# A change to a kernel

A Trainium2 kernel in Tile. Each change is traced through the code before it is run; then its result is given, and at the end why.

## The inputs

From the reference program:

~~~python
kernel_name = 'mk_flamingo_gated_d2_seqx_r2_5f9576'
~~~

The reference program's inputs, by name, type and shape:

~~~text
x: float32 [8, 100, 512]
ctx_1024: float32 [8, 722, 512]
mask_BxS2_ik0: int32 [8, 722]
g_xattn: float32 [2]
g_ffn: float32 [2]
L0_xattn_Wq: float32 [512, 512]
L0_xattn_bq: float32 [512]
L0_xattn_Wk: float32 [512, 512]
L0_xattn_bk: float32 [512]
L0_xattn_Wv: float32 [512, 512]
L0_xattn_bv: float32 [512]
L0_ffn_w1_w: float32 [2048, 512]
L0_ffn_w1_s: float32 [2048]
L0_ffn_w2_w: float32 [2048, 512]
L0_ffn_w2_s: float32 [2048]
L0_ffn_h1_w: float32 [2048, 2048]
L0_ffn_h1_s: float32 [2048]
L0_ffn_h2_w: float32 [2048, 2048]
L0_ffn_h2_s: float32 [2048]
L0_ffn_w3_w: float32 [512, 2048]
L0_ffn_w3_s: float32 [512]
L1_xattn_Wq: float32 [512, 512]
L1_xattn_bq: float32 [512]
L1_xattn_Wk: float32 [512, 512]
L1_xattn_bk: float32 [512]
L1_xattn_Wv: float32 [512, 512]
L1_xattn_bv: float32 [512]
L1_xattn_Wo: float32 [512, 512]
L1_xattn_bo: float32 [512]
L1_ffn_w_gate: float32 [2048, 512]
L1_ffn_w_up: float32 [2048, 512]
L1_ffn_w_down: float32 [512, 2048]
~~~

## The kernel

This version passes the check below. Parts that the changes do not touch are left out, as marked.

~~~python
import math
from contextlib import ExitStack
import concourse.bass as bass
import concourse.tile as tile
from concourse import mybir
from concourse._compat import with_exitstack
from concourse.masks import make_identity
F32 = mybir.dt.float32
F32R = mybir.dt.float32r
BF16 = mybir.dt.bfloat16
FP8 = mybir.dt.float8e4
I32 = mybir.dt.int32
U16 = mybir.dt.uint16
AF = mybir.ActivationFunctionType
ALU = mybir.AluOpType
AX = mybir.AxisListType
PSUM = bass.MemoryType.PSUM
ET = mybir.EngineType
ORDERED = {ET.PE, ET.DVE, ET.Activation, ET.Pool, ET.SP}
B, S, D = 8, 100, 512
SK = 722
H, W = 16, 32
T = B * S
P = 128
KC = D // P
HID = 2048
HC = HID // P
HALF = SK // 2
NK = 6
PARTS = ([(0, 384), (384, 338)], [(0, 362), (362, 360)])
SPLIT_PARTS = [(0, 242), (242, 240), (482, 240)]
KEYS = (
# ... lines 33 to 35 left out
TH, BH = T // 2, B // 2
EPS = 1e-5
MASK_C = 10000.0
MAGIC = 12582912.0
LOWEST = -3.0e38
HIGH = 1.0 - 2.0**-13
LEAP = 4096.0
BY_TANH = range(B - 3)
MM = 1.0 / 600
def flow(tc: tile.TileContext, a: dict, out: bass.AP, verdict):
    nc = tc.nc
    short = verdict is not None
    top = ExitStack()
    top.enter_context(tc.manual_schedule(engines=ORDERED))
    def pool(es, name, bufs=1, side="left", **kw):
        name = name if short else name + "_all"
        return es.enter_context(
            tc.tile_pool(name=name, bufs=bufs, side=side, reuse_waits="tile", **kw)
        )
    const = pool(top, "const")
    small = pool(top, "small", 4)
    rows = pool(top, "rows", 2)
    kv_even = pool(top, "kv_even")
    wts = pool(top, "wts")
    xts = pool(top, "xts")
    ps_sc = pool(top, "ps_sc", 4, space=PSUM)
    ps_p = pool(top, "ps_p", 2, space=PSUM)
    ps_t = pool(top, "ps_t", 2, space=PSUM)
    rooms = {}
    def load(name, shape, tag, home=const, src=None):
        t = home.tile(shape, F32, tag=tag, name=tag)
        nc.sync.dma_start(t, a[name] if src is None else src)
        return t
    def room(shape, name, dtype=F32):
        return wts.tile(shape, dtype, tag="w", name=name, bufs=3)
    def more_room(shape, name, dtype=F32):
        return rooms["more"].tile(shape, dtype, tag="w", name=name)
    def half_room(shape, name, dtype=F32):
        return wts.tile(shape, dtype, tag="half", name=name, bufs=2)
    def weights(src, shape, name):
        t = room(shape, name)
        nc.sync.dma_start(t, src)
        return t
    def in_halves(src, name):
        chunks = []
        for h in range(2):
            t = half_room([P, KC // 2, D], name)
            nc.sync.dma_start(t, src[:, h * KC // 2 : (h + 1) * KC // 2, :])
            chunks += [t[:, c, :] for c in range(KC // 2)]
        return chunks
    def four(tag, dtype=F32):
        return [xts.tile([P, TH], dtype, tag=f"{tag}{c}", name=f"{tag}{c}") for c in range(KC)]
    state = {"fill": iter(()), "owed": 0.0, "pace": 1.0, "spare": iter(())}
    def take(us):
        state["owed"] += us * state["pace"]
        while state["owed"] > 0:
            spent = next(state["fill"], None)
            if spent is None:
                state["owed"] = 0.0
                return
            state["owed"] -= spent
    def refill(made, pace=1.0):
        state["fill"] = made
        state["pace"] = pace
        state["owed"] = 0.0
    mv = const.tile([S, B, 2], F32, tag="mv", name="mv")
    def ln_stats(b):
        st = small.tile([S, 6], F32, tag="st", name="st")
        nc.vector.bn_stats(st, x[:, b, :])
        nc.vector.bn_aggr(mv[:, b, :], st)
    def ln_root(b0, b1, by_scalar=False):
        n = b1 - b0
        v = small.tile([S, n], F32, tag="ln_v", name="ln_v")
        nc.vector.tensor_scalar_add(v, mv[:, b0:b1, 1], EPS)
        r = small.tile([S, n], F32, tag="ln_r", name="ln_r")
        if by_scalar:
            nc.scalar.activation(r, v, AF.Sqrt)
            nc.vector.reciprocal(r, r)
        else:
            nc.gpsimd.tensor_tensor(r, v, root[:, :n], ALU.pow)
        return v, r
    def ln_rstd(v, r):
        n = v.shape[1]
        u = small.tile([S, n], F32, tag="ln_u", name="ln_u")
        nc.vector.tensor_mul(u, r, r)
        nc.vector.tensor_mul(u, u, v)
        nc.vector.tensor_scalar(u, u, -0.5, 1.5, ALU.mult, ALU.add)
        rstd = small.tile([S, n], F32, tag="ln_rstd", name="ln_rstd")
        nc.vector.tensor_mul(rstd, r, u)
        return rstd
    def ln_apply(dst, b, rstd):
        nc.vector.tensor_scalar(dst, x[:, b, :], mv[:, b, 0:1], rstd, ALU.subtract, ALU.mult)
    def ln_turned(h, by_scalar):
        rstd = ln_rstd(*ln_root(h * BH, (h + 1) * BH, by_scalar))
        def normal(i):
            xn = rows.tile([S, D], F32, tag="row", name="xn")
            ln_apply(xn, h * BH + i, rstd[:, i : i + 1])
            return xn
        xn = normal(0)
        yield None, None
        for i in range(BH):
            pt = ps_t.tile([P, KC, S], F32, tag="pst", name="ps_xn")
# ... lines 138 to 143 left out
    def load_ctx(i, part, beside=None):
        k0, kn = PARTS[i // B][part]
        t = rooms["ctx"].tile([P, KC, PARTS[0][0][1]], F32, tag="ctxT", name=f"ctxT{i}_{part}")
        if beside is None:
            nc.sync.dma_start(t[:, :, :kn], a["ctxT"][i % B][:, :, k0 : k0 + kn])
        else:
            for c in range(KC):
                nc.sync.dma_start(beside[0][:, c, :], beside[1][:, c, :])
                nc.sync.dma_start(t[:, c, :kn], a["ctxT"][i % B][:, c, k0 : k0 + kn])
        ctx_tiles[i, part] = t
    def split_ctx(i, part, idle=False):
        k0, kn = SPLIT_PARTS[part]
        sets = [
            rooms["ctx"].tile([P, KC, SPLIT_PARTS[0][1]], F32R, tag=t, name=t, bufs=2)
# ... lines 158 to 160 left out
        for half in range(2):
            cs = slice(half * KC // 2, (half + 1) * KC // 2)
            raw = rooms["ctx"].tile([P, KC // 2, SPLIT_PARTS[0][1]], F32, tag="ctx_raw", name="ctx_raw")
# ... lines 164 to 175 left out
        ctx_tiles[i, part] = sets
    def split_weights(src, rooms3, name, by_vector=True):
        raws = []
        for half in range(2):
            raw = half_room([P, KC // 2, D], name)
            nc.sync.dma_start(raw, src[:, half * KC // 2 : (half + 1) * KC // 2, :])
            raws.append(raw)
        sets = []
        yield sets
        halves = [slice(half * KC // 2, (half + 1) * KC // 2) for half in range(2)]
        sets += [home([P, KC, D], f"{name}_{t}", F32R) for home, t in zip(rooms3, "gm")]
        g, m = sets
        for cs, raw in zip(halves, raws):
# ... lines 189 to 217 left out
    def projections(i, wk, wv, bk, more):
        home = rooms["kv_odd"] if i % 2 else kv_even
        layer = i // B
        kT = home.tile([P, KC, SK], F32, tag="kT", name=f"kT{i}")
        v = [home.tile([P, NK, D // 2], F32, tag=f"v{h}", name=f"v{h}_{i}") for h in range(2)]
        if more and not layer:
            load_ctx(i + 1, 0)
        def make_split():
            for part, (k0, kn) in enumerate(SPLIT_PARTS):
# ... lines 227 to 231 left out
                for oc in range(KC):
                    ps = ps_p.tile([P, 512], F32, tag="ps", name="ps_k")
# ... lines 234 to 243 left out
                for half in range(2):
                    cols = slice(half * 256, (half + 1) * 256)
                    for kc, (r0, rn) in enumerate(KEYS[1]):
                        if not k0 <= r0 < k0 + kn:
                            continue
                        ps = ps_p.tile([P, 512], F32, tag="ps", name="ps_v")
# ... lines 250 to 257 left out
        def make():
            for part, (k0, kn) in enumerate(PARTS[layer]):
# ... lines 260 to 266 left out
                for oc, c in order:
                    if c == 0:
                        sums[oc] = home.tile([P, 512], F32, tag=tag, name="ps_k")
# ... lines 270 to 285 left out
                for kc, (r0, rn) in enumerate(KEYS[layer]):
                    if not k0 <= r0 < k0 + kn:
                        continue
                    ps = ps_p.tile([P, 512], F32, tag="ps", name="ps_v")
# ... lines 290 to 304 left out
    def queries(h, wq, bq, xT, dst, by_scalar=False):
# ... lines 306 to 313 left out
        for oc in range(KC):
            ps = ps_t.tile([P, 512], F32, tag="pst", name="ps_q")
# ... lines 316 to 327 left out
    def turned_room():
        return [
            rooms["pT"].tile([P, TH], F32, tag="pT", name="xT", bufs=6) for _ in range(KC)
        ]
    def attention(layer, kv, follow, qT, bias_of, between, beyond, wo, bv, bo, pick):
        gate = tg[:S, layer : layer + 1]
        def scores(b, oc, h, kT, bias, ps, m2):
            cols = slice(h * HALF, (h + 1) * HALF)
            q0 = b % BH * S
            sc = []
            for j in range(4):
                rs = slice(j * W, (j + 1) * W)
                t = ps_sc.tile([P, 512], F32, tag="sc", name="sc")
                nc.tensor.matmul(
                    t[:S, :HALF],
                    qT[b // BH][oc][rs, q0 : q0 + S],
                    kT[rs, oc, cols],
                    start=True,
                    stop=True,
                )
                sc.append(t)
            for j in range(4):
                nc.vector.tensor_tensor_reduce(
                    ps[j][:, cols],
                    sc[j][:S, :HALF],
                    bias[:, cols],
                    1.0,
                    LOWEST,
                    ALU.add,
                    ALU.max,
                    m2[:, j, h : h + 1],
                )
        def exponents(oc, ps, m2, sums):
            negm = small.tile([S, 4], F32, tag="negm", name="negm")
            nc.vector.reduce_max(negm, m2, axis=AX.X, negate=True)
            yield
            for j in range(4):
# ... lines 365 to 372 left out
        def turn(ps, c, vector):
            k0, kn = KEYS[layer][c]
            bank = ps_t.tile([P, 512], F32, tag="pst", name="ps_pT")
            pt = bank[:, : 4 * S].rearrange("p (j s) -> p j s", j=4)
            for j in range(4):
                nc.tensor.transpose(pt[:kn, j, :], ps[j][:, k0 : k0 + kn], ident[:S, :S])
            sb = rooms["pT"].tile([P, 4, S], F32, tag="pT", name="pT", bufs=6)
            if vector and c % 2:
                nc.vector.tensor_copy(sb[:kn], pt[:kn])
            else:
                nc.scalar.copy(sb[:kn], pt[:kn])
            return sb, bank[:, 4 * S : 5 * S]
        def values(oc, v, pT, o, oT):
            for c, (k0, kn) in enumerate(KEYS[layer]):
                for j in range(4):
                    cols = slice((4 * oc % 8 + j) * W, (4 * oc % 8 + j + 1) * W)
                    nc.tensor.matmul(
                        o[j * W : (j + 1) * W, :],
                        v[oc // 2][:kn, c, cols],
                        pT[c][:kn, j, :],
                        start=(c == 0),
                        stop=(c == NK - 1),
                    )
            nc.vector.tensor_copy(oT[:, oc, :], o)
        def finish(b, oT, sums):
            rinv = small.tile([S, H], F32, tag="rinv", name="rinv")
            nc.vector.reciprocal(rinv, sums)
            yield
            if wo is None:
                pt = ps_t.tile([P, 512], F32, tag="pst", name="ps_ob")
# ... lines 403 to 405 left out
                t = rows.tile([S, D], F32, tag="row", name="t")
# ... lines 407 to 409 left out
                    rinv.unsqueeze(2).to_broadcast([S, H, W]),
                    ALU.mult,
                )
                nc.vector.tensor_add(t, t, bv)
            else:
                pr = ps_t.tile([P, 512], F32, tag="pst", name="ps_rT")
                nc.tensor.transpose(pr[:H, :S], rinv, ident[:S, :S])
                yield
                rT = small.tile([H, S], F32, tag="rT", name="rT")
                nc.vector.tensor_copy(rT, pr[:H, :S])
                yield
                pt = ps_t.tile([P, KC, S], F32, tag="pst", name="ps_r")
                for c in range(KC):
                    nc.tensor.matmul(pt[:, c, :], pick[c // 2][:, c % 2, :, :], rT, start=True, stop=True)
                yield
                nc.vector.tensor_mul(oT, oT, pt)
                yield
                ps = ps_t.tile([P, 512], F32, tag="pst", name="ps_wo")
                for c in range(KC):
                    nc.tensor.matmul(
                        ps[:S, :], oT[:, c, :], wo[c], start=(c == 0), stop=(c == KC - 1)
                    )
                yield
                t = rows.tile([S, D], F32, tag="row", name="t")
                nc.vector.tensor_add(t, ps[:S, :], bo)
            yield
            nc.vector.scalar_tensor_tensor(x[:, b, :], t, gate, x[:, b, :], ALU.mult, ALU.add)
            ln_stats(b)
        held = None
        exps = ending = iter(())
        def settle():
            b0, oc0, v0, ps0, oT0, sums0 = held
            vector = layer == 0 or b0 < B - 1
            dealt = (0, 4) if vector else (0, 2, 4)
            got = []
            for c in range(NK):
                got.append(turn(ps0, c, vector))
                take(0.74)
                if c in dealt:
                    next(exps, None)
                next(state["spare"], None)
            values(oc0, v0, [g[0] for g in got], got[NK - 2][1], oT0)
            if oc0 < KC - 1:
                return iter(())
            end = finish(b0, oT0, sums0)
            next(end)
            return end
        nxt = kv
        for b in range(B):
            for _ in state["fill"]:
                pass
            kT, v = nxt[:2]
            nxt = follow(b)
            refill(nxt[2], 0.88 if layer and b < B - 1 else 1.0)
            bias = bias_of(b)
            sums = small.tile([S, H], F32, tag="sums", name="sums")
            if layer:
                oT = xts.tile([P, KC, S], F32, tag=f"xc{2 + b % 2}", name="oT")
            else:
                oT = rooms["oT"].tile([P, KC, S], F32, tag="oT", name="oT")
            for oc in range(KC):
                ps = [rooms["p"].tile([S, SK], F32, tag="p", name="p") for _ in range(4)]
                m2 = small.tile([S, 4, 2], F32, tag="m2", name="m2")
                scores(b, oc, 0, kT, bias, ps, m2)
                for i in range(5):
                    next(exps, None)
                    take(0.66)
                    if i:
                        next(ending, None)
                for _ in exps:
                    pass
                scores(b, oc, 1, kT, bias, ps, m2)
                exps = exponents(oc, ps, m2, sums)
                for _ in range(3):
                    take(0.73)
                    next(ending, None)
                for _ in ending:
                    pass
                next(exps)
                between(b, oc)
                if held is not None:
                    ending = settle()
                held = (b, oc, v, ps, oT, sums)
                beyond(b, oc)
        def last():
            for _ in exps:
                yield
            take(1.5)
            for _ in settle():
                yield
        return last()
    WT = F32R if short else F32
    COST = TH / 2400 * (1 if short else 4) + 0.016
    def block(src, shape, name):
        w = room(shape, name, WT)
        nc.gpsimd.dma_start(w, src)
        return w
    def split(two, cols, src):
        if short:
            nc.scalar.copy(two[0][:, cols], src)
            nc.vector.tensor_sub(two[1][:, cols], src, two[0][:, cols].bitcast(F32))
        else:
            nc.scalar.copy(two[0][:, cols], src)
    HI_LO = (("xa", "xc"), ("xb", "xa")) if short else (("xa",), ("xb",))
    def normalised(h, tags, by_scalar=False):
        xs = list(zip(*[four(t, WT) for t in tags]))
        for cols, pt in ln_turned(h, by_scalar):
            if pt is not None:
                for c in range(KC):
                    split(xs[c], cols, pt[:, c, :])
            yield xs
    def product(acc, w, ins):
        for c, two in enumerate(ins):
            for k, part in enumerate(two):
                nc.tensor.matmul(
                    acc[:, :TH],
                    w[:, c, :],
                    part,
                    start=(c == 0 and k == 0),
                    stop=(c == len(ins) - 1 and k == len(two) - 1),
                )
                if (c, k) < (len(ins) - 1, len(two) - 1):
                    yield COST
    def feed_forward(hf, xs, sets, work, hooks):
        everything = slice(0, TH)
        def parts(home, oc):
            tags = ("hi", "lo") if short else ("hi",)
            return [
                home(oc).tile([P, TH], WT, tag=f"{t}{oc}", name=f"{t}{oc}") for t in tags
            ]
        h = []
        for op in range(HC // 2):
            w = block(a["w12"][op], [P, 2, 2, KC, P], "w12")
            next(work[0], None)
            for j in range(2):
                oc = 2 * op + j
                acc = []
                for m in range(2):
                    acc.append(ps_sc.tile([P, 512], F32, tag="sc", name="ps_h"))
                    yield from product(acc[m], w[:, m, j, :, :], xs)
                    if m == 0:
                        g = homes[1, 0].tile([P, TH], F32, tag="g", name="g", bufs=2)
                        nc.scalar.activation(
                            g, acc[0][:, :TH], AF.Silu, scale=scales["w1_s"][:, oc : oc + 1]
                        )
                        yield COST
# ... lines 556 to 559 left out
                split(two, everything, g)
                h.append(two)
                yield COST
        for layer, m in enumerate(("h1", "h2")):
            outs = []
            for oc in range(HC):
                w = block(a[m + "_w"][oc], [P, HC, P], m)
                acc = ps_sc.tile([P, 512], F32, tag="sc", name="ps_h")
                yield from product(acc, w, h)
                g = homes[1, 0].tile([P, TH], F32, tag="g", name="g", bufs=2)
                nc.scalar.activation(
# ... lines 571 to 573 left out
                split(two, everything, g)
                outs.append(two)
                next(work[1 + layer], None)
                yield COST
            h = outs
            for _ in work[1 + layer]:
                pass
        hooks[0]()
        yT = four("xc")
        acc = [ps_sc.tile([P, 512], F32, tag="sc", name="ps_w3") for _ in range(KC)]
        for q in range(HC // KC):
            w = block(a["w3_w"][q], [P, KC, D], "w3")
            if q == HC // KC - 1:
                hooks[1]()
            for oc in range(KC):
                cols = slice(oc * P, (oc + 1) * P)
                for c in range(KC):
                    for k, part in enumerate(h[q * KC + c]):
# ... lines 592 to 596 left out
                        yield COST
                if q == HC // KC - 1:
                    nc.scalar.activation(
                        yT[oc], acc[oc][:, :TH], AF.Identity, scale=s3g[:, oc : oc + 1]
                    )
        hooks[2]()
        for i in range(BH):
            pt = ps_t.tile([P, 512], F32, tag="pst", name="ps_y")
# ... lines 605 to 613 left out
    def inspections():
        blocks = [a["w12"][i].rearrange("p a b c d -> p (a b c d)") for i in range(HC // 2)]
        blocks += [a[m][i].rearrange("p a b -> p (a b)") for m in ("h1_w", "h2_w") for i in range(HC)]
        blocks += [a["w3_w"][i].rearrange("p a b -> p (a b)") for i in range(HC // KC)]
        n = HID // 2
        blocks = [src[:, h * n : (h + 1) * n] for src in blocks for h in range(2)]
        home = rooms["seen"]
        seen = home.tile([P, n], I32, tag="seen", name="seen")
        part = home.tile([P, n], I32, tag="part", name="part")
        nc.gpsimd.memset(seen, 0)
        def fetch(src):
            w = home.tile([P, n], F32, tag="w_seen", name="w_seen", bufs=2)
            nc.gpsimd.dma_start(w, src)
            return w
# ... lines 628 to 636 left out
        worst = small.tile([P, 1], F32, tag="worst", name="worst")
        nc.vector.reduce_max(worst, seen, axis=AX.X)
        yield
        pt = ps_t.tile([P, 512], F32, tag="pst", name="ps_seen")
        nc.tensor.transpose(pt[:1, :P], worst, ident)
        most = small.tile([1, 1], F32, tag="most", name="most")
# ... lines 643 to 646 left out
    NAMES = ("w_gate", "w_up", "w_down")
    def mean_weights():
        for name in NAMES:
            sums = small.tile([P, 8], F32, tag="w_sums", name="w_sums")
            for i in range(8):
                w = half_room([P, HID // 2], name)
                cols = slice(i % 2 * HID // 2, (i % 2 + 1) * HID // 2)
                nc.sync.dma_start(w, a[name][i // 2][:, cols])
                yield
                nc.scalar.activation(w, w, AF.Abs, accum_out=sums[:, i : i + 1])
            yield
            row = small.tile([P, 1], F32, tag="w_row", name="w_row")
            nc.vector.reduce_sum(row, sums, axis=AX.X)
            yield
            tot = ps_t.tile([P, 512], F32, tag="pst", name="ps_mean")
            nc.tensor.matmul(tot[:, 0:1], ones, row, start=True, stop=True)
            mean = const.tile([P, 1], F32, tag=name + "_m", name=name + "_m")
            nc.vector.tensor_scalar(mean, tot[:, 0:1], 1.0 / (D * HID), 1e-5, ALU.mult, ALU.max)
            inv = const.tile([P, 1], F32, tag=name + "_i", name=name + "_i")
            nc.vector.reciprocal(inv, mean)
            quant[name] = mean, inv
        mg, mu, md = (quant[name][0] for name in NAMES)
        k = [const.tile([P, 1], F32, tag=f"q_k{i}", name=f"q_k{i}") for i in range(5)]
# ... lines 670 to 675 left out
    dram = top.enter_context(
        tc.tile_pool(name="dram" if short else "dram_all", bufs=1, space=bass.MemoryType.DRAM)
    )
    def quantise_weights():
        pieces = [(name, i) for name in NAMES for i in range(8)]
        for name in NAMES:
            quant[name] += (dram.tile([P, 4, HID], FP8, tag=name, name=name + "_dram"),)
        def fetch(name, i):
            w = half_room([P, HID // 2], name)
            cols = slice(i % 2 * HID // 2, (i % 2 + 1) * HID // 2)
            nc.sync.dma_start(w, a[name][i // 2][:, cols])
            return w, cols
        ahead = fetch(*pieces[0])
        yield
        for k, (name, i) in enumerate(pieces):
# ... lines 691 to 695 left out
            t = rows.tile([P, HID // 2], FP8, tag="row", name="w_small")
            nc.vector.tensor_scalar(t, w, 1.0, None, ALU.min, saturate=False)
            nc.sync.dma_start(quant[name][2][:, i // 2, cols], t)
            yield
    def fetch_quantised():
        for name in NAMES:
            t = more_room([P, 4, HID], name + "_q", FP8)
            nc.sync.dma_start(t, quant[name][2])
            quant[name] = quant[name][:2] + (t,)
    factors = const.tile([S, B, 3], F32, tag="factors", name="factors")
    turned_rows, roots = {}, {}
    def token_roots(b0, b1):
        v, r = ln_root(b0, b1)
        for b in range(b0, b1):
            roots[b] = v[:, b - b0 : b - b0 + 1], r[:, b - b0 : b - b0 + 1]
    def quantised_token_rows(b):
        k = quant["k"]
        rstd = ln_rstd(*roots[b])
        yield
        xn = rows.tile([S, D], F32, tag="row", name="xn4")
        ln_apply(xn, b, rstd)
        yield
        am = small.tile([S, 1], F32, tag="q_am", name="q_am")
        nc.vector.reduce_max(am, xn, axis=AX.X, apply_absolute_value=True)
        nc.vector.tensor_scalar_max(am, am, 1e-5)
        yield
        s = small.tile([S, 1], F32, tag="q_s", name="q_s")
        nc.vector.reciprocal(s, am)
        nc.vector.tensor_scalar_mul(s, s, 127.0)
        nc.vector.tensor_scalar(xn, xn, s, MAGIC, ALU.mult, ALU.add)
        yield
        xq = rows.tile([S, D], BF16, tag="xq", name="xq", bufs=1)
        nc.vector.tensor_scalar(xq, xn, MAGIC, 127.0, ALU.subtract, ALU.min)
        yield
        f = factors[:, b, :]
        if b in BY_TANH:
            nc.vector.tensor_mul(f[:, 0:1], am, k[0][:S])
            nc.vector.tensor_scalar(f[:, 1:2], am, am, k[1][:S], ALU.mult, ALU.mult)
        else:
            nc.vector.tensor_mul(f[:, 0:1], am, k[3][:S])
            nc.vector.tensor_mul(f[:, 1:2], am, k[4][:S])
        nc.vector.tensor_scalar_mul(f[:, 2:3], f[:, 1:2], 127.0)
        turned_rows[b] = xq
    def turn_token_rows(b):
        xq = turned_rows[b]
        pt = ps_t.tile([P, 8, S], BF16, tag="pst", name="ps_xq")
        for c in range(KC):
            nc.tensor.transpose(pt[:, c, :], xq[:, c * P : (c + 1) * P], ident_bf[:S, :S])
        if b % 2 == 0:
            turned_rows["pair"] = xts.tile([P, 2, KC, S], BF16, tag=f"xb{b // 2}", name="xqT")
        turned_rows[b] = turned_rows["pair"][:, b % 2]
        nc.scalar.copy(turned_rows[b], pt[:, :KC, :])
    def hidden_rows(b):
        xqT = turned_rows[b]
        h = room([S, HID], "hid")
        m4 = small.tile([S, 4], F32, tag="q_m4", name="q_m4")
        for oc in range(HID // 512):
            cols = slice(oc * 512, (oc + 1) * 512)
            acc = []
            for name, home, tag in (("w_gate", ps_sc, "sc"), ("w_up", ps_p, "ps")):
                ps = home.tile([P, 512], F32, tag=tag, name="ps_gu")
                acc.append(ps)
                for c in range(KC):
                    nc.tensor.matmul(
                        ps[:S, :],
                        xqT[:, c, :],
                        quant[name][2][:, c, cols],
                        start=(c == 0),
                        stop=(c == KC - 1),
                    )
                    if c < KC - 1:
                        yield STEP
                if len(acc) == 1:
                    g = rows.tile([S, 512], F32, tag="row", name="g4")
                    func = AF.Tanh if b in BY_TANH else AF.Silu
                    nc.scalar.activation(g, ps[:S, :], func, scale=factors[:, b, 0:1])
                    yield STEP
            if b in BY_TANH:
                nc.vector.scalar_tensor_tensor(g, g, 1.0, acc[0][:S, :], ALU.add, ALU.mult)
            nc.vector.tensor_mul(h[:, cols], g, acc[1][:S, :])
            nc.vector.reduce_max(
                m4[:, oc : oc + 1], h[:, cols], axis=AX.X, apply_absolute_value=True
            )
            yield STEP
        return h, m4
    STEP = D / 2400 + 0.002
    def quantised_hidden(b, h, m4):
        am = small.tile([S, 1], F32, tag="q_am", name="q_am")
        nc.vector.reduce_max(am, m4, axis=AX.X)
        nc.vector.tensor_scalar(am, am, factors[:, b, 1:2], 1e-5, ALU.mult, ALU.max)
        s = small.tile([S, 1], F32, tag="q_s", name="q_s")
        nc.vector.reciprocal(s, am)
        nc.vector.tensor_mul(s, s, factors[:, b, 2:3])
        fd = small.tile([S, 1], F32, tag="fd", name="fd")
        nc.vector.tensor_mul(fd, am, quant["k"][2][:S])
        hq = rooms["q2"].tile([S, HID], BF16, tag="hq", name="hq", bufs=2)
        engine = nc.gpsimd if b < B - 2 else nc.vector
        engine.tensor_scalar(h, h, s, MAGIC, ALU.mult, ALU.add)
        engine.tensor_scalar(hq, h, -MAGIC, 1.0, ALU.add, ALU.mult)
        return hq, fd
    def down_rows(b, hq, fd):
        hqT = rooms["q2"].tile([P, HC, S], BF16, tag="hqT", name="hqT", bufs=2)
        for q in range(2):
            pt = ps_t.tile([P, 8, S], BF16, tag="pst", name="ps_hq")
            for c in range(8):
                k = q * 8 + c
                nc.tensor.transpose(pt[:, c, :], hq[:, k * P : (k + 1) * P], ident_bf[:S, :S])
            nc.scalar.copy(hqT[:, q * 8 : (q + 1) * 8, :], pt)
            yield 0.5
        ps = ps_p.tile([P, 512], F32, tag="ps", name="ps_down")
        for c in range(HC):
            nc.tensor.matmul(
                ps[:S, :],
                hqT[:, c, :],
                quant["w_down"][2][:, c // KC, (c % KC) * D : (c % KC + 1) * D],
                start=(c == 0),
                stop=(c == HC - 1),
            )
            if c < HC - 1:
                yield STEP
        y = rows.tile([S, D], F32, tag="row", name="y4")
        nc.vector.scalar_tensor_tensor(y, ps[:S, :], fd, x[:, b, :], ALU.mult, ALU.add)
        nc.sync.dma_start(out[b], y)
        yield STEP
    def ffn_quantised():
        held = None
        for b in range(B - 1):
            h, m4 = yield from hidden_rows(b)
            now = quantised_hidden(b, h, m4)
            if held is not None:
                yield from down_rows(b - 1, *held)
            held = now
        yield from down_rows(B - 2, *held)
    left, right = ExitStack(), ExitStack()
    if short:
        rooms["seen"] = pool(left, "seen")
    masks = pool(left, "masks", 2)
    rooms["ctx"] = pool(left, "ctx0", 3)
    rooms["kv_odd"] = pool(right, "kv_odd0", side="right")
    rooms["p"] = pool(right, "p0", 8, side="right")
    rooms["pT"] = pool(right, "pT0", side="right")
    rooms["oT"] = pool(right, "oT0", 2, side="right")
    bk = load("L0_bk", [P, KC], "bk0")
    wk = room([P, KC, D], "wk0")
    load_ctx(0, 0, (wk, a["L0_Wk"]))
    wv = weights(a["L0_Wv"], [P, KC, D], "wv0")
    x = const.tile([S, B, D], F32, tag="x", name="x")
# ... lines 843 to 846 left out
    bq = load("L0_bq", [P, KC], "bq0")
    bv = load(None, [S, D], "brow", const, a["L0_bv"].partition_broadcast(S))
    gates = const.tile([P, 4], F32, tag="gates", name="gates")
    nc.sync.dma_start(gates[:, 0:2], a["g_xattn"].partition_broadcast(P))
    nc.sync.dma_start(gates[:, 2:4], a["g_ffn"].partition_broadcast(P))
    ident = const.tile([P, P], F32, tag="ident", name="ident")
    make_identity(nc, ident)
    ident_bf = const.tile([P, P], BF16, tag="ident_bf", name="ident_bf")
    nc.vector.tensor_copy(ident_bf, ident)
    ones = const.tile([P, P], F32, tag="ones", name="ones")
    nc.vector.memset(ones, 1.0)
    zero = const.tile([S, 1], F32, tag="zero", name="zero")
    nc.vector.memset(zero, 0.0)
    root = const.tile([S, BH], F32, tag="root", name="root")
    nc.vector.memset(root, -0.5)
    tg = const.tile([P, 4], F32, tag="tg", name="tg")
    def mask_bias(b):
        mf = masks.tile([S, SK], F32, tag="mask", name="mask")
# ... lines 865 to 872 left out
        mm = small.tile([S, 1], F32, tag="mask_m", name="mask_m")
# ... lines 874 to 877 left out
    biases = {}
    kv = projections(0, wk, wv, bk, True)
    refill(kv[2])
    qT = [four("xa"), four("xb")]
    for b in range(BH):
        ln_stats(b)
    made = queries(0, wq, bq, turned_room(), qT[0])
    next(made)
    take(19.5)
    for i, _ in enumerate(made):
        take(1.1)
        if i >= BH:
            ln_stats(i)
    made = queries(1, wq, bq, turned_room(), qT[1])
    next(made)
    take(2.2)
    for _ in made:
        take(1.1)
    nc.scalar.activation(tg, gates, AF.Tanh)
    for _ in mask_bias(0):
        pass
    wk1 = weights(a["L1_Wk"], [P, KC, D], "wk1")
    bk1 = load("L1_bk", [P, KC], "bk1")
    later = {}
    def follow0(b):
        if b + 1 < B:
            return projections(b + 1, wk, wv, bk, True)
        later["kv"] = projections(B, wk1, later["wv"], bk1, False)
        return later["kv"]
    entering = iter(())
    def between0(b, oc):
        nonlocal entering
        for _ in range(4 if 4 * (b * KC + oc) < 2 * (HC // 2 + 2 * HC + HC // KC) else 0):
            next(inspected, None)
        if (b, oc) in ((B - 1, KC - 3), (B - 1, KC - 2)):
            next(inspected, None)
        if oc == 1 and b + 1 < B:
            state["spare"] = mask_bias(b + 1)
            next(state["spare"])
        if oc == 2:
            for _ in state["spare"]:
                pass
        if (b, oc) == (B - 2, KC - 1):
            later["wv"] = weights(a["L1_Wv"], [P, KC, D], "wv1")
            entering = normalised(0, HI_LO[0])
    def beyond0(b, oc):
        if (b, oc) >= (B - 2, KC - 1):
            later["xs"] = next(entering)
    ending = attention(0, kv, follow0, qT, lambda b: biases[b], between0, beyond0, None, bv, None, None)
    for _ in inspected:
        pass
    for _ in state["fill"]:
        pass
    left.close()
    scales = {k: load(k, [P, HC], k) for k in ("w1_s", "w2_s", "h1_s", "h2_s")}
    s3g = load(None, [P, KC], "s3", const, a["w3_s"].rearrange("o (c p) -> p (o c)", p=P))
    nc.vector.tensor_scalar_mul(s3g, s3g, tg[:, 2:3])
    homes = {(1, 0): pool(left, "hidden1a")}
    def home_1(oc):
        return homes[1, 2 * oc // HC]
    def home_2(oc):
        return homes[2, 0]
    def nothing(*_):
        pass
    def second_tokens():
        for later["xs"] in normalised(1, HI_LO[1], True):
            yield
    means, quantising = mean_weights(), quantise_weights()
    def beside_first():
        for _ in range(HC // 4):
            for n in range(2):
                for _ in range(1 + n):
                    next(means)
                yield
    def beside_hidden():
        for i in range(HC):
            for _ in range(2 if i % 4 == 3 else 1):
                next(means, None)
            yield
    def beside_second():
        tokens = second_tokens()
        for i in range(HC):
            if i % 3 == 0:
                next(tokens, None)
            next(quantising)
            yield
        for _ in tokens:
            pass
# ... lines 966 to 974 left out
    for _ in ending:
# ... lines 976 to 979 left out
    for _ in state["fill"]:
        pass
    second = {}
    def second_queries():
        wq = in_halves(a["L1_Wq"], "wq1")
        bq = load("L1_bq", [P, KC], "bq1")
        second["bq"] = bq
        second["qT"] = [four("xb")]
        made = queries(0, wq, bq, four("xc"), second["qT"][0], True)
        next(made)
        yield
        yield
        yield from made
    def keys_ahead():
        second["wk"] = split_weights(a["L1_Wk"], [more_room] * 3, "wk1")
        next(second["wk"])
        yield
    def make_room():
        left.close()
        rooms["more"] = pool(left, "more", 3)
        rooms["ctx"] = pool(ctx1, "ctx1")
        for sets in second["wk"]:
            second["wk"] = sets
        split_ctx(B + 1, 0, True)
        second["wv"] = split_weights(a["L1_Wv"], [room] * 3, "wv1", False)
        next(second["wv"])
    def make_values():
        next(second["wv"])
    def make_more_room():
        right.close()
        rooms["kv_odd"] = pool(right, "kv_odd1", side="right")
        rooms["p"] = pool(right, "p1", 8, side="right")
        rooms["pT"] = pool(right, "pT1", side="right")
    def end_values():
        for sets in second["wv"]:
            second["wv"] = sets
    def after(*parts):
        for part in parts:
            yield from part
    ctx1 = ExitStack()
    refill(
        feed_forward(
            1,
            later["xs"],
            (home_2, home_1, home_2),
            (quantising, after(quantising, second_queries()), keys_ahead()),
            [make_room, make_values, make_more_room, end_values],
        )
    )
    for _ in state["fill"]:
        pass
    second["wq"] = in_halves(a["L1_Wq"], "wq1")
    wo = []
    bo = load(None, [S, D], "brow", const, a["L1_bo"].partition_broadcast(S))
    pick = []
    def output_bias():
        for g in range(2):
            t = xts.tile([H, 2, 4, W], F32, tag=f"xc{g}", name="pick")
# ... lines 1038 to 1043 left out
            )
            pick.append(t)
        bv = rows.tile([S, D], F32, tag="row", name="bv1")
        nc.sync.dma_start(bv, a["L1_bv"].partition_broadcast(S))
        wo.extend(in_halves(a["L1_Wo"], "wo1"))
        yield
        pt = ps_t.tile([P, KC, S], F32, tag="pst", name="ps_bvT")
        for c in range(KC):
            nc.tensor.transpose(pt[:, c, :], bv[:, c * P : (c + 1) * P], ident[:S, :S])
        bvr = rooms["pT"].tile([P, KC, S], F32, tag="pT", name="bvr", bufs=6)
        nc.vector.tensor_copy(bvr, pt)
        take(0.7)
        ps = ps_t.tile([P, 512], F32, tag="pst", name="ps_bv")
        for c in range(KC):
            nc.tensor.matmul(
                ps[:S, :], bvr[:, c, :], wo[c], start=(c == 0), stop=(c == KC - 1)
            )
        nc.vector.tensor_add(bo, ps[:S, :], bo)
        yield
    def follow1(b):
        if b + 1 < B:
            return projections(B + b + 1, second["wk"], second["wv"], bk1, b + 2 < B)
        ctx1.close()
        rooms["q2"] = pool(left, "q2")
        return None, None, ffn_quantised()
    outputs = output_bias()
    def between1(b, oc):
        if (b, oc) == (0, 0):
            second["qT"].append(four("xa"))
            for _ in queries(1, second["wq"], second["bq"], turned_room(), second["qT"][1], True):
                take(0.7)
        if b == 0 and oc < 2:
            next(outputs)
        if (b, oc) == (B - 2, KC - 1):
            fetch_quantised()
        if (b, oc) in rooting:
            token_roots(*rooting[b, oc])
        for _ in state["spare"]:
            pass
        if (b, oc) in turning:
            turn_token_rows(turning[b, oc] - 1)
        if (b, oc) in rounding:
            state["spare"] = quantised_token_rows(rounding[b, oc])
    rooting = {(3, 3): (0, 3), (4, 1): (3, 4), (5, 1): (4, 5), (6, 1): (5, 6), (7, 1): (6, 7)}
    rounding = {(4, 0): 0, (4, 2): 1, (5, 0): 2, (5, 2): 3, (6, 0): 4, (6, 2): 5, (7, 2): 6}
    turning = {(4, 2): 1, (5, 0): 2, (5, 2): 3, (6, 0): 4, (6, 2): 5, (7, 0): 6, (7, 3): 7}
    ending = attention(
        1,
        later["kv"],
        follow1,
        second["qT"],
        lambda b: zero.to_broadcast([S, SK]),
        between1,
        nothing,
        wo,
        None,
        bo,
        pick,
    )
    for _ in ending:
        take(1.1)
    token_roots(B - 1, B)
    for _ in quantised_token_rows(B - 1):
        take(0.8)
    turn_token_rows(B - 1)
    take(1.2)
    made = hidden_rows(B - 1)
    while True:
        try:
            next(made)
            take(0.1)
        except StopIteration as end:
            h, m4 = end.value
            break
    hq, fd = quantised_hidden(B - 1, h, m4)
    for _ in state["fill"]:
        pass
    for _ in down_rows(B - 1, hq, fd):
        pass
    for es in (left, right, top):
        es.close()
@with_exitstack
def flamingo_gated(ctx: ExitStack, tc: tile.TileContext, a: dict, out: bass.AP):
    nc = tc.nc
    keep = ctx.enter_context(tc.tile_pool(name="verdict", bufs=1))
    verdict = keep.tile([1, 1], I32, tag="verdict", name="verdict")
    flow(tc, a, out, verdict)
    general = nc.values_load(verdict[0:1, 0:1], min_val=0, max_val=1)
    with tc.If(general == 1):
        flow(tc, a, out, None)
def _layout(i):
    import numpy as np
    def square(w):
        return w.T.reshape(KC, P, D).transpose(1, 0, 2)
    def column(v):
        return v.reshape(-1, P).T
    def row(v):
        return v.reshape(1, -1)
    def paired(w):
        return w.reshape(HC // 2, 2, P, KC, P).transpose(0, 4, 1, 3, 2)
    def hidden(w):
        return w.reshape(HC, P, HC, P).transpose(0, 3, 2, 1)
    def back(w):
        return w.T.reshape(HC // KC, KC, P, D).transpose(0, 2, 1, 3)
    r = {
        "x": i["x"].transpose(1, 0, 2),
        "ctxT": i["ctx_1024"].transpose(0, 2, 1).reshape(B, KC, P, SK).transpose(0, 2, 1, 3),
        "mask": i["mask_BxS2_ik0"],
        "g_xattn": row(i["g_xattn"]),
        "g_ffn": row(i["g_ffn"]),
        "w12": np.stack([paired(i["L0_ffn_w1_w"]), paired(i["L0_ffn_w2_w"])], axis=2),
        "h1_w": hidden(i["L0_ffn_h1_w"]),
        "h2_w": hidden(i["L0_ffn_h2_w"]),
        "w3_w": back(i["L0_ffn_w3_w"]),
        "w3_s": row(i["L0_ffn_w3_s"]),
        "L1_Wo": square(i["L1_xattn_Wo"]),
        "L1_bo": row(i["L1_xattn_bo"]),
        "w_gate": i["L1_ffn_w_gate"].T.reshape(KC, P, HID),
        "w_up": i["L1_ffn_w_up"].T.reshape(KC, P, HID),
        "w_down": back(i["L1_ffn_w_down"]).reshape(HC // KC, P, HID),
    }
    for k in ("w1_s", "w2_s", "h1_s", "h2_s"):
        r[k] = column(i["L0_ffn_" + k])
    for layer in ("L0", "L1"):
# ... lines 1168 to 1170 left out
        r[f"{layer}_bk"] = column(i[f"{layer}_xattn_bk"])
        r[f"{layer}_bv"] = row(i[f"{layer}_xattn_bv"])
    return {k: np.ascontiguousarray(v) for k, v in r.items()}
def kernel(**inputs):
    import concourse.bacc as _bacc
    import numpy as np
    from concourse.bass_utils import run_bass_kernel_spmd as _run
    laid = _layout({k: np.asarray(v) for k, v in inputs.items()})
    nc = _bacc.Bacc("TRN2", target_bir_lowering=False, num_devices=1)
    arrays, args = {}, {}
    for name, v in laid.items():
        arrays[f"in_{name}"] = v
        args[name] = nc.dram_tensor(
            f"in_{name}", v.shape, mybir.dt.from_np(v.dtype), kind="ExternalInput"
        ).ap()
    out = nc.dram_tensor("out_0", (B, S, D), F32, kind="ExternalOutput").ap()
    with tile.TileContext(nc) as tc:
        flamingo_gated(tc, args, out)
    r = _run(nc, [arrays], core_ids=[0])
    return r.results[0]["out_0"]
~~~

## The check

Each version is built for the chip and then run in the instruction-level simulator with its race detector on. The run must end, and the outputs must be finite and agree with the reference within bounds. A version can fail by a data race, a semaphore race, a deadlock, NaN or inf, wrong values, a read of memory that it has not written, or a refusal by the build. The simulator fills memory that was never written with NaN and refuses most reads of bytes that still belong to an earlier tile. Tile gives a tile its slot at its first write; tiles of one tag take their slots in the order in which the code first writes them, while other ready work may be reordered; a deadlock over slots is found when the kernel is built.

## Change 1, to the kernel above

~~~diff
--- before.py
+++ after.py
@@ -86,10 +86,22 @@
     def four(tag, dtype=F32):
         return [xts.tile([P, TH], dtype, tag=f"{tag}{c}", name=f"{tag}{c}") for c in range(KC)]
     state = {"fill": iter(()), "owed": 0.0, "pace": 1.0, "spare": iter(())}
-    def take(us):
+    products = []
+    def next_product():
+        while products:
+            spent = next(products[0], None)
+            if spent is not None:
+                return spent
+            products.pop(0)
+        return None
+    def take(us, product=False):
         state["owed"] += us * state["pace"]
         while state["owed"] > 0:
-            spent = next(state["fill"], None)
+            spent = next_product() if product else None
+            if spent is None:
+                spent = next(state["fill"], None)
+            if spent is None:
+                spent = next_product()
             if spent is None:
                 state["owed"] = 0.0
                 return
@@ -416,7 +428,7 @@
                 nc.tensor.transpose(pr[:H, :S], rinv, ident[:S, :S])
                 yield
                 rT = small.tile([H, S], F32, tag="rT", name="rT")
-                nc.vector.tensor_copy(rT, pr[:H, :S])
+                nc.scalar.copy(rT, pr[:H, :S])
                 yield
                 pt = ps_t.tile([P, KC, S], F32, tag="pst", name="ps_r")
                 for c in range(KC):
@@ -429,10 +441,12 @@
                     nc.tensor.matmul(
                         ps[:S, :], oT[:, c, :], wo[c], start=(c == 0), stop=(c == KC - 1)
                     )
-                yield
+                if b < B - 1:
+                    yield
                 t = rows.tile([S, D], F32, tag="row", name="t")
                 nc.vector.tensor_add(t, ps[:S, :], bo)
-            yield
+            if wo is None or b < B - 1:
+                yield
             nc.vector.scalar_tensor_tensor(x[:, b, :], t, gate, x[:, b, :], ALU.mult, ALU.add)
             ln_stats(b)
         held = None
@@ -473,7 +487,7 @@
                 scores(b, oc, 0, kT, bias, ps, m2)
                 for i in range(5):
                     next(exps, None)
-                    take(0.66)
+                    take(0.66, True)
                     if i:
                         next(ending, None)
                 for _ in exps:
@@ -747,12 +761,15 @@
         nc.scalar.copy(turned_rows[b], pt[:, :KC, :])
     def hidden_rows(b):
         xqT = turned_rows[b]
+        if b == BY_TANH.stop:
+            t = small.tile([S, 1], F32, tag="silu", name="silu")
+            nc.scalar.activation(t, zero, AF.Silu)
         h = room([S, HID], "hid")
         m4 = small.tile([S, 4], F32, tag="q_m4", name="q_m4")
         for oc in range(HID // 512):
             cols = slice(oc * 512, (oc + 1) * 512)
             acc = []
-            for name, home, tag in (("w_gate", ps_sc, "sc"), ("w_up", ps_p, "ps")):
+            for name, home, tag in (("w_gate", ps_sc, "sc"), ("w_up", ps_sc, "sc")):
                 ps = home.tile([P, 512], F32, tag=tag, name="ps_gu")
                 acc.append(ps)
                 for c in range(KC):
@@ -766,7 +783,7 @@
                     if c < KC - 1:
                         yield STEP
                 if len(acc) == 1:
-                    g = rows.tile([S, 512], F32, tag="row", name="g4")
+                    g = rooms["q2"].tile([S, 512], F32, tag="g4", name="g4", bufs=2)
                     func = AF.Tanh if b in BY_TANH else AF.Silu
                     nc.scalar.activation(g, ps[:S, :], func, scale=factors[:, b, 0:1])
                     yield STEP
@@ -793,15 +810,18 @@
         engine.tensor_scalar(h, h, s, MAGIC, ALU.mult, ALU.add)
         engine.tensor_scalar(hq, h, -MAGIC, 1.0, ALU.add, ALU.mult)
         return hq, fd
-    def down_rows(b, hq, fd):
-        hqT = rooms["q2"].tile([P, HC, S], BF16, tag="hqT", name="hqT", bufs=2)
+    def turn_hidden(b, hq):
+        hqT = rooms["q2"].tile([P, HC, S], BF16, tag="hqT", name="hqT", bufs=4)
         for q in range(2):
             pt = ps_t.tile([P, 8, S], BF16, tag="pst", name="ps_hq")
             for c in range(8):
                 k = q * 8 + c
                 nc.tensor.transpose(pt[:, c, :], hq[:, k * P : (k + 1) * P], ident_bf[:S, :S])
             nc.scalar.copy(hqT[:, q * 8 : (q + 1) * 8, :], pt)
+            turned_rows[b, "hidden"] = hqT
             yield 0.5
+    def down_rows(b, fd):
+        hqT = turned_rows[b, "hidden"]
         ps = ps_p.tile([P, 512], F32, tag="ps", name="ps_down")
         for c in range(HC):
             nc.tensor.matmul(
@@ -820,12 +840,18 @@
     def ffn_quantised():
         held = None
         for b in range(B - 1):
-            h, m4 = yield from hidden_rows(b)
-            now = quantised_hidden(b, h, m4)
-            if held is not None:
-                yield from down_rows(b - 1, *held)
-            held = now
-        yield from down_rows(B - 2, *held)
+            made = hidden_rows(b)
+            for k in range(4 * 8):
+                yield next(made)
+                if k == 23 and held is not None:
+                    yield from turn_hidden(b - 1, held[0])
+                    products.append(down_rows(b - 1, held[1]))
+            try:
+                next(made)
+            except StopIteration as end:
+                h, m4 = end.value
+            held = quantised_hidden(b, h, m4)
+        later["rows"] = held
     left, right = ExitStack(), ExitStack()
     if short:
         rooms["seen"] = pool(left, "seen")
@@ -1104,7 +1130,7 @@
         take(1.1)
     token_roots(B - 1, B)
     for _ in quantised_token_rows(B - 1):
-        take(0.8)
+        take(1.0, True)
     turn_token_rows(B - 1)
     take(1.2)
     made = hidden_rows(B - 1)
@@ -1118,7 +1144,19 @@
     hq, fd = quantised_hidden(B - 1, h, m4)
     for _ in state["fill"]:
         pass
-    for _ in down_rows(B - 1, hq, fd):
+    while next_product() is not None:
+        pass
+    hq6, fd6 = later["rows"]
+    for _ in turn_hidden(B - 2, hq6):
+        pass
+    made = down_rows(B - 2, fd6)
+    for _ in range(HC // 2):
+        next(made)
+    for _ in turn_hidden(B - 1, hq):
+        pass
+    for _ in made:
+        pass
+    for _ in down_rows(B - 1, fd):
         pass
     for es in (left, right, top):
         es.close()
~~~

### Trace

1. Hunks in order.
 - `take` and `next_product`: a list `products` of deferred generators. `take(us, True)` advances a product first; otherwise the fill goes first and products are the fallback.
 - `finish`: the `rT` copy moves from the vector to the scalar engine (PSUM to SBUF); for `b == B - 1` in layer 1 two yields go.
 - `attention`: the first five takes of each `oc` become `take(0.66, True)`.
 - `hidden_rows`: a dummy Silu into `small` tag `silu`; the up product moves from `ps_p` to `ps_sc` tag `sc` (4 banks); `g4` moves from `rows` to `q2`, tag `g4`, bufs 2.
 - `turn_hidden` and `down_rows` are split; `hqT` gets bufs 4, passed through `turned_rows[b, "hidden"]`.
 - `ffn_quantised`: row b-1 is turned after k = 23 of row b, and its `down_rows` goes into `products`; the last row goes to `later["rows"]`.
 - Tail: `take(1.0, True)`, drain of the fill, then of products, then rows 6 and 7.

2. `nc.scalar.copy(rT, pr[:H, :S])`: ScalarE may read PSUM and write SBUF, and `pr` is written by the transpose just before. `rT` is read by the `pick` matmuls afterwards. Legal. The removed yields only move emission points; `t` and its reader keep their order.

3. Silu dummy: `zero` is [S, 1] and memset at the start, `t` has no reader. It is emitted once, at b = 5. Closed.

4. PSUM tag `sc`: during attention a hidden row may hold gate and up (2 slots) across `scores`, which writes four tiles. Does that jam? The matmuls for j = 0, 1 take the free slots; the reduce for j = 0 needs only `sc[0]` and frees it for j = 2. All earlier DVE work is already satisfiable. In the tail, `hidden_rows(7)` and the fill's row each hold at most two, total 4. Allocation comes from the free slots, so this closes exactly at four.

5. Tag `g4`, bufs 2: each stream has one live `g` at a time, and two streams run in the tail. Fits. Tag `row`, bufs 2: `xn4` or `t` live plus a `y4` that is written and sent at once. Spare rows finish inside `settle` (six `next` calls for five yields), before `ending` writes `t`. Fits.

6. Is `turned_rows[b, "hidden"]` set before `down_rows` reads it? It is set at q = 0, and the append follows the whole `turn_hidden`. Yes. In the tail, `later["rows"]` is set when the fill ends, and the fill is drained first. Closed.

7. Tag `fd`: `small.tile([S, 1], F32, tag="fd", name="fd")` comes from `pool(top, "small", 4)`, so four slots. `fd(b)` is written in `quantised_hidden(b)` and last read by `scalar_tensor_tensor(y, ps[:S, :], fd, ...)` at the sixteenth step of `down_rows(b)`. That step is now deferred. How many are live at once? This needs the pacing.

8. Costs: STEP = 512/2400 + 0.002 = 0.2153. A hidden row has 32 yields = 6.89. A turn costs 1.0. A product has 16 yields = 3.445. In fill time F: row 0 ends at 6.89 and each later row adds 7.89. `fd1` is written at 14.78, `fd2` 22.67, `fd3` 30.56, `fd4` 38.45, `fd5` 46.34, `fd6` 54.23. Products are appended at 13.06, 20.95, 28.84, 36.73, 44.62, 52.5.

9. The fill is started at b = 7 with pace 1.0. Each `oc` gives 5 x 0.66 = 3.3 (product first), then 3 x 0.73 + 6 x 0.74 = 6.63 (fill).
 - oc 0: no product, F = 9.93.
 - oc 1: after four of five takes F = 13.06; the fifth appends product 0 and steps the fill to 13.27. No product step. F about 19.86.
 - oc 2: 3.3 goes to product 0, about one step short of the end; F about 26.49.
 - oc 3: product 0 ends, product 1 nearly ends; F about 33.1.

10. After the loop, `for _ in ending: take(1.1)` prefers the fill. The remaining `exps` yields number e; the body of `exponents` is partly left out. Then 1.5, six 0.74, and four remaining `finish` yields of 1.1: F = 33.1 + 1.1e + 1.5 + 4.44 + 4.4 = 43.4 + 1.1e. With one yield per j, three of them are spent by `dealt = (0, 2, 4)` and e is 1, so F is about 44.6. `fd4` was written meanwhile with `fd1`, `fd2`, `fd3` live: exactly four, still possible.

11. `quantised_token_rows(7)` has five yields, each `take(1.0, True)`: 5.0 to products. This ends product 1 (0.28 left) and product 2 (3.445), and gives about 1.3 to product 3. Total product time so far is 3.3 + 3.3 + 5.0 = 11.6, while four products need 13.78. Product 3 stays unfinished.

12. `take(1.2)` and 32 times `take(0.1)` go to the fill: F is about 49. `fd5` is written on the way: live `fd3`, `fd4`, `fd5`. `quantised_hidden(7)` then writes `fd7`: live 3, 4, 5, 7, all four slots.

13. Next comes `for _ in state["fill"]: pass`. The fill is in row 6 (49 < 54.2). It turns row 5, appends product 5, and ends with `quantised_hidden(6)`, which writes `fd6`. No product advances in this drain. `fd6` is a fifth live tile. The earliest reader that could free a slot is the `y` instruction of product 3, emitted only in `while next_product() is not None`, later on DVE. `ET.DVE` is in `ORDERED`, so DVE keeps code order: the `fd6` multiply waits for a slot freed by an instruction behind it on the same engine. That is a cycle.

14. Could another e avoid it? With e = 2, F is about 50, the same end. With e of 3 or more, `fd5` at 46.34 would be reached before product 1 gets its last step, with `fd1` to `fd4` live: the same cycle earlier. Rounding of owed time is a step or two, against ten missing steps of product 3.

15. Remaining place: `hqT`, bufs 4. At the write of `hqT5` rows 3, 4 and 5 are live, so it fits; the buffer that grew is not the one that runs out. `hq`, bufs 2: `hq5` is turned before `hq6` is written beside `hq7`. Fits.

16. Weighing: engine legality, PSUM and the `g4`, `row`, `hq`, `hqT` rings close. The `fd` ring has four slots for five live tiles, and DVE order makes the wait circular on every schedule. The forecast is a slot deadlock found when the kernel is built; the only uncertainty is the pacing through the omitted part of `exponents`.

Verdict before the run: it deadlocks (chance of passing: 10 in 100).

### Result

The version deadlocked.

~~~text
DeadlockException: Deadlock detected!
Tile fd_16903 (needed by I-16904, InstTensorTensor from kernel.py::807) is waiting for a slot of tag 'fd' (without tag= or offset=, a tile's tag is its name) of pool 'small' (bufs=4); all of that tag's slots are held by fd_16358, fd_16529, fd_16753, fd_16839.
Tile ps_down_16942 (needed by I-16943, InstMatmult from kernel.py::827) is waiting for a slot of tag 'ps' of pool 'ps_p' (bufs=2); all of that tag's slots are held by ps_down_16711, ps_down_16922.
If the tiles on a line above must be live at the same time, raise bufs= for their tag or give some of them another tag.
  line 1225, in kernel: with tile.TileContext(nc) as tc:
~~~

## Trying a fix

Step 13 found this: `fd_16903`, written by I-16904, is row 6's fifth live tile. `fd_16358`, `fd_16529`, `fd_16753` and `fd_16839` fit rows 3, 4, 5 and 7. Product 3's reader follows on ordered DVE. The `ps_down` line is downstream. A fifth `fd` slot is needed; the deferral can stay.

~~~diff
--- before.py
+++ after.py
@@ -804,5 +804,5 @@
         nc.vector.reciprocal(s, am)
         nc.vector.tensor_mul(s, s, factors[:, b, 2:3])
-        fd = small.tile([S, 1], F32, tag="fd", name="fd")
+        fd = small.tile([S, 1], F32, tag="fd", name="fd", bufs=5)
         nc.vector.tensor_mul(fd, am, quant["k"][2][:S])
         hq = rooms["q2"].tile([S, HID], BF16, tag="hq", name="hq", bufs=2)
~~~

Rows 3, 4, 5, 7 and 6 then hold the five slots, so row 6's multiply can run and DVE reaches product 3's `y`, which frees a `ps_down` slot too. Later products run serially, and the `hq` and `hqT` rings hold by steps 6 and 15. The new slot stores one float per partition, so space is a small risk. A fault hidden behind the deadlock, such as a race in the tail, is the larger one. Chance of passing: 85 in 100.

The patched version passed the check.

The pass confirms that five `fd` slots suffice for the code order this schedule produces, in the simulator only, since the patched version was not run on a chip. It cures the fault and gives up nothing of the change. How much room the pool has left was not shown. The forecast rests the `hq` and `hqT` rings on "steps 6 and 15", but step 6 treats only when `turned_rows[b, "hidden"]` and `later["rows"]` are set; step 15 treats the rings.

## Why change 1 failed

A write may wait for a slot as long as the reader that frees the slot does not itself have to wait for that write. Where both are on one engine that keeps code order, the reader must therefore stand ahead of the write. The message names the wait and the four tiles that hold the slots; `ET.DVE` in `ORDERED` and the code order of the tail put the reader behind the write.

Before the change, `ffn_quantised` ran `down_rows(b - 1, *held)` straight after `quantised_hidden(b, h, m4)`. At most two rows of the fill and row 7 then held an `fd`, within four slots.

On a chip. The build stops while the instructions are being ordered, so no program exists and nothing reaches a chip.

The trace in hindsight. Step 13 decided it, and it holds; the pass with one more slot bears out its count of five. Recounting steps 11 and 14 gives the same figures: 11.6 of product time against 13.78 for four products, so product 3 is about ten steps short. Step 10 took one yield per j in `exponents`, a left-out part; step 14 tested other counts and expected a cycle each time. The secondary `ps` wait was not named in the trace and needed no repair of its own. Steps 4, 5 and 15 let `sc`, `g4`, `hq` and `hqT` close, and the patched version passed with those rings untouched.

To carry over. When a consumer is deferred into a queue of generators, count the live tiles of every tag it still reads, not only of the buffer that was enlarged. Where a write needs one slot more than the tag has, check whether every reader that could free a slot has to wait for that write, through code order on an ordered engine or through its data.
